# A change to a kernel

A Trainium2 kernel in raw Bass. Each change is traced through the code before it is run; then its result is given, and at the end why.

## The inputs

From the reference program:

~~~python
kernel_name = 'mk_rec_standalone_d1_rec_r8_160dc5'
~~~

The reference program's inputs, by name, type and shape:

~~~text
r_items: int32 [512, 50]
r_inputs: int32 [512, 50]
r_alias_inputs: int32 [512, 50]
L0_rec_item_features: float32 [12501, 128]
L0_rec_adj_row: int32 [150000]
L0_rec_adj_col: int32 [150000]
L0_rec_adj_val: float32 [150000]
L0_rec_emb: float32 [12501, 128]
L0_rec_w_1: float32 [256, 128]
L0_rec_w_2: float32 [128, 1]
L0_rec_glu1_w: float32 [128, 128]
L0_rec_glu1_b: float32 [128]
L0_rec_glu2_w: float32 [128, 128]
~~~

## The kernel

This version passes the check below. Parts that the changes do not touch are left out, as marked.

~~~python
from contextlib import ExitStack
import concourse.bass as bass
from concourse import mybir
ALU = mybir.AluOpType
ACT = mybir.ActivationFunctionType
AX_X = mybir.AxisListType.X
F32 = mybir.dt.float32
BF16 = mybir.dt.bfloat16
I32 = mybir.dt.int32
I16 = mybir.dt.int16
P = 128
W_K = 12.0
EPS = 1e-12
LAYERS = 2
def ge(eng, sem, value):
    if isinstance(value, int) and value <= 0:
        return
    eng.wait_ge(sem, value)
def recommender_program(nc, items, inputs, alias, features, adj_row, adj_col, adj_val, emb,
                        w_1, w_2, glu1_w, glu1_b, glu2_w, out):
    B, L = items.shape
    N, D = emb.shape
    E = adj_row.shape[0]
    BT = B // P
    BUCKET = 256
    NB = -(-N // BUCKET)
    ROWS = NB * BUCKET
    COLS = E // P
    TAIL = E - COLS * P
    C = 8
    CA = 5
    SG = 8
    GR = -(-(COLS + 1) // (C * SG))
    R = 4
    NK = -(-(SG * C * P + NB * (R - 1)) // (R * P))
    LC = NK * R
    GC = SG * C
    H = GC // 2
    SKIP = NK // 2 + 1
    RANK = 19
    BIG = float(2 ** 23)
    LAST = -(-(COLS + 1 - (GR - 1) * GC) // C)
    Q = 4
    ECOLS = (GR * SG + Q) * C
    assert GR % 2 == 1 and C == 8 and NB == 49 and 1 < LAST < SG and SG % Q == 0
    assert SG * C * P + NB * (R - 1) + SKIP * R <= (P - 1) * LC and LC == 2 * (SKIP * R - 2)
    T = 24
    NT = -(-((E + GR * NB * (R - 1) + NB * (P - 1)) // P) // T) * T
    NST = NT // T
    FAR = float(2 ** 20)
    SR, PR, LEAD = 8, 4, 4
    PACE, AHEAD = 8, 12
    assert NT <= N and NST % 2 == 0 and SG % Q == 0 and D == P and 0 < TAIL < P and T % SR == 0 and SR % PR == 0 and LEAD <= PR
    LOOP = 2 * min(NST // 2 - 1, L // 2, NB // 2)
    LG = 4
    NG = -(-L // LG)
    NR = 4
    NS = -(-N // 512)
    REM = N - (NS - 1) * 512
    assert 2 * NG >= NS
    TC = [T * (NST * n // 3) for n in range(4)]
    FITS = "a tile's offset is 256 times the buckets that begin at or before it, less one: 0 to ROWS - 256"
    assert T % 4 == 0 and max(TC[n + 1] - TC[n] for n in range(3)) <= 512
    with ExitStack() as ctx:
        def sb(name, shape, dt=F32):
            return ctx.enter_context(nc.sbuf_tensor(name, shape, dt))
        def sem(name):
            return ctx.enter_context(nc.semaphore(name))
        slots = nc.dram_tensor("sorted_edges", [NT * P // R, 2 * R], F32).ap()
        table1 = nc.dram_tensor("table1", [ROWS, D], F32).ap()
        combined = nc.dram_tensor("combined", [ROWS, D], F32).ap()
        acc = sb("acc", [P, ROWS])
        big = sb("big", [P, ROWS])
        ring = sb("ring", [P, 2 * L * D])
        at = [0]
        def carve(base, words, dt=F32):
            v = base[:, at[0]:at[0] + words]
            at[0] += words
            return v if dt == F32 else v.bitcast(dt)
        e_row = carve(big, ECOLS, I32)
        e_col = carve(big, ECOLS, I32)
        bkt_i = carve(big, ECOLS, I32)
        col_f = carve(big, ECOLS)
        pay = at[0]
        code = carve(big, ECOLS)
        e_val = carve(big, ECOLS)
        bkt = carve(big, ECOLS // 2, BF16)
        at_c = big[:, 0:Q * C * 2 * LC].rearrange("p (h t w n) -> p h t w n", h=Q, t=C, w=2)
        assert Q * C * 2 * LC <= 4 * ECOLS
        pays = big[:, pay:pay + 2 * ECOLS].rearrange("p (w e) -> p e w", w=2)
        block_at = carve(big, NK * P)
        iota_c = carve(big, LC * C // 2, BF16).rearrange("p (c t) -> p c t", t=C)
        hot_c = carve(big, Q * LC * C // 2, BF16).rearrange("p (h c t) -> p h c t", h=Q, t=C)
        pairs = carve(big, NB * (GC // 2 + 2) // 2, BF16).rearrange("p (b t) -> p b t", t=GC // 2 + 2)
        assert at[0] <= ROWS
        at[0] = 0
        tile_iota = carve(ring, NT)
        tile_ge = carve(ring, NT // 2, BF16)
        tally = ring[:, at[0]:at[0] + NB * GC].bitcast(BF16).rearrange("p (h b t) -> p h b t", h=2, t=GC)
        assert NB * GC <= Q * C * P
        at_p = carve(ring, Q * C * P).rearrange("p (h t n) -> p h t n", h=Q, t=C)
        begun = carve(ring, NK * P)
        gofs = carve(ring, GR * NB).rearrange("p (g b) -> p g b", g=GR)
        delta = carve(ring, GR * (NB + 1)).rearrange("p (g b) -> p g b", g=GR)
        dstep = carve(ring, GR * (NB + 1)).rearrange("p (g b) -> p g b", g=GR)
        hot_b = carve(ring, NB * GC // 2, BF16).rearrange("p (b t) -> p b t", t=GC)
        assert at[0] <= 2 * L * D
        sorted_rows = big[:, 0:-(-NT // P) * 2 * P].rearrange("p (m s w) -> p m s w", w=2, s=P)
        at[0] = 0
        m_lo = carve(ring, NT)
        m_val = carve(ring, NT)
        m_col = carve(ring, NT, I32)
        m_code = ring[:, at[0]:at[0] + NT].bitcast(I32)
        msg = carve(ring, 2 * T * D).rearrange("p (s d) -> p s d", d=D)
        onehot = carve(ring, SR * BUCKET).rearrange("p (s r) -> p s r", r=BUCKET)
        assert at[0] <= 2 * L * D
        at[0] = 0
        nh1 = carve(big, L * P)
        xT = carve(big, 2 * LG * P).rearrange("p (s n) -> p s n", s=2)
        ysum = carve(big, 2 * LG * P).rearrange("p (s n) -> p s n", s=2)
        nh2 = carve(big, 2 * LG * P).rearrange("p (s n) -> p s n", s=2)
        hsum = carve(big, 4 * D).rearrange("p (s d) -> p s d", s=4)
        hrow = carve(big, D)
        hsT = carve(big, P)
        bias2 = carve(big, P)
# ... lines 126 to 130 left out
        normed = carve(big, NR * 2 * D).rearrange("p (s q d) -> p s q d", s=NR, q=2)
        assert at[0] <= ROWS
        seq = ring[:, :].rearrange("p (h l d) -> p h l d", h=2, l=L)
        stage = sb("stage", [P, 4 * 512 * 2])
        ostage = stage[:, :].rearrange("p (s n) -> p s n", s=4)
# ... lines 136 to 142 left out
        iota_bc = sb("iota_bc", [P, NB, GC], BF16)
# ... lines 144 to 154 left out
        at[0] = 0
        counts = [carve(stage, GR * NB, dt).rearrange("p (g b) -> p g b", b=NB) for dt in (F32, I32, F32, F32)]
        gcnt, gpad_i, gpad, gcum = counts
        at[0] = 0
# ... lines 159 to 207 left out
        bank = [ctx.enter_context(nc.psum_tensor(f"bank{i}", [P, 512], F32)) for i in range(8)]
        row_p = bank[0][:, 0:P]
        row_c = bank[1][:, 0:LC]
        def in_bank(bt, k, q):
            return bank[q + (2 * (k % 2) if bt == 0 else 0)]
        def octv(b):
            return bank[b][:, 0:NB * C].rearrange("p (b t) -> p b t", t=C)
        def group_bank(g):
            return bank[4 + 2 * (g % 2)]
# ... lines 217 to 234 left out
        s_toff = sem("s_toff")
        s_oh = sem("s_oh")
        s_pre = sem("s_pre")
        s_rk = sem("s_rk")
# ... lines 239 to 241 left out
        s_valv = sem("s_valv")
        s_pm = sem("s_pm")
        s_bg = sem("s_bg")
        s_dst = sem("s_dst")
        s_to = sem("s_to")
        s_gev = sem("s_gev")
        s_sct = sem("s_sct")
        s_free = sem("s_free")
        s_mtr = sem("s_mtr")
        s_mtc = sem("s_mtc")
        s_mta = sem("s_mta")
        s_meta = sem("s_meta")
        s_mr = sem("s_mr")
        s_mrdy = sem("s_mrdy")
        s_iota = sem("s_iota")
        s_g = [sem(f"s_g{u}") for u in range(2 * T)]
        s_S = sem("s_S")
        s_mm = sem("s_mm")
        s_acc = sem("s_acc")
        s_t1 = sem("s_t1")
        s_t1a = sem("s_t1a")
        s_t1v = sem("s_t1v")
        s_t1w = sem("s_t1w")
        s_eld = sem("s_eld")
        s_fld = sem("s_fld")
# ... lines 267 to 310 left out
        GRP = 7
        assert NB % GRP == 0
        emb_full = N // P
        emb_rest = N - emb_full * P
# ... lines 315 to 317 left out
        acc_rows = acc[:, :].rearrange("p (g d) -> p g d", d=D)
        ring_rows = ring[:, 0:ROWS].rearrange("p (g d) -> p g d", d=D)
        @block.sync
        def _(sp):
            sp.wait_ge(s_init, 3)
            for n, (dst, src) in enumerate(((e_row, adj_row), (e_col, adj_col), (e_val, adj_val))):
                sp.dma_start(dst[:, 0:COLS], src[0:COLS * P].rearrange("(p t) -> p t", t=COLS)).then_inc(s_edge, 16)
                sp.dma_start(dst[0:TAIL, COLS:COLS + 1],
                             src[COLS * P:E].rearrange("(p t) -> p t", t=1)).then_inc(s_edge, 16)
            sp.wait_ge(s_blank, 2)
            sp.dma_start(slots.rearrange("(p x) w -> p (x w)", p=P), acc[:, 0:NT * 2]).then_inc(s_zero, 16)
            sp.wait_ge(s_free, GR + 3)
            lines = slots.rearrange("(j x) w -> j (x w)", x=P // R)
            full = NT // P
            sp.dma_start(big[:, 0:full * 2 * P].rearrange("p (m w) -> p m w", m=full),
                         lines[0:full * P, :].rearrange("(m p) w -> p m w", p=P)).then_inc(s_meta, 16)
            sp.dma_start(big[0:NT - full * P, full * 2 * P:(full + 1) * 2 * P], lines[full * P:NT, :]
                         ).then_inc(s_meta, 16)
            for r in range(NB // GRP):
                sp.wait_ge(s_t1a, (GRP * (r + 1) + 1) // 2)
                sp.wait_ge(s_t1v, (GRP * (r + 1)) // 2)
                a, b = 2 * GRP * r, 2 * GRP * (r + 1)
                sp.dma_start(tab[0][:, a:b, :], big_rows[:, a:b, :]).then_inc(s_t1w, 16)
            sp.wait_ge(s_t1w, 16 * (NB // GRP))
            sp.dma_start(big_rows[:, 0:emb_full, :],
                         emb[0:emb_full * P, :].rearrange("(g p) d -> p g d", p=P)).then_inc(s_eld, 16)
            sp.wait_ge(s_fz, 1)
            sp.dma_start(big_rows[0:emb_rest, emb_full, :], emb[emb_full * P:N, :]).then_inc(s_eld, 16)
            sp.wait_ge(s_ec, NB)
            sp.dma_start(big_rows[0:emb_rest, emb_full, :], features[emb_full * P:N, :]).then_inc(s_fld, 16)
            sp.dma_start(big_rows[:, 0:emb_full, :],
                         features[0:emb_full * P, :].rearrange("(g p) d -> p g d", p=P)).then_inc(s_fld, 16)
            for r in range(NB // GRP):
                sp.wait_ge(s_cmb, GRP * (r + 1))
                a, b = 2 * GRP * r, 2 * GRP * (r + 1)
                sp.dma_start(tab[1][:, a:b, :], ring_rows[:, a:b, :]).then_inc(s_cw, 16)
            for bt in range(BT):
                for q in range(-(-NS // 2)):
                    m = (-(-NS // 2)) * bt + q
                    sp.wait_ge(s_sca, m + 1)
                    if 2 * q + 1 < NS:
                        sp.wait_ge(s_scv, (NS // 2) * bt + q + 1)
                    a, b = 1024 * q, min(1024 * q + 1024, N)
                    sp.dma_start(out[bt * P:(bt + 1) * P, a:b], ostage[:, m % 4, 0:b - a]).then_inc(s_out[m % 4], 16)
            total = (-(-NS // 2)) * BT
            for i in range(4):
                sp.wait_ge(s_out[i], 16 * ((total - i + 3) // 4))
        @block.gpsimd
        def _(pool):
# ... lines 367 to 396 left out
            def opened(n, waits):
                pool.wait_ge(s_gate, n + 1)
                for s, v in waits:
                    ge(pool, s, v)
                pool.tensor_tensor(gate[:, 0:1], gate[:, 1:2], gate[:, 1:2], ALU.add).then_inc(s_gate, 1)
            def scatter(g, h):
                opened(g, [(s_gev, g + 3), (s_to, g + 2)])
                for k in range(NK):
                    pool.indirect_dma_start(slots, bass.IndirectOffsetOnAxis(block_to[:, h, k:k + 1], 0),
                                            moved[:, h, k * R:(k + 1) * R, :].rearrange("p r w -> p (r w)"), None,
                                            bounds_check=NT * P // R - 1, oob_is_err=False).then_inc(s_sct, 16)
                pool.wait_ge(s_free, g + 3)
                pool.wait_ge(s_sct, 16 * NK * (g + 1))
                pool.tensor_tensor(gate[:, 2:3], gate[:, 1:2], gate[:, 1:2], ALU.add).then_inc(s_free, 1)
# ... lines 411 to 416 left out
            def gather_step(layer, source, c, h):
                pool.wait_ge(s_mr, NST * layer + c + 1)
                for u in range(T):
                    s = h * T + u
                    if u % PACE == 0:
                        ge(pool, s_mm, NT * layer + T * c + u - AHEAD)
                    pool.indirect_dma_start(msg[:, s, :], None, source,
                                            bass.IndirectOffsetOnAxis(cring[:, s:s + 1], 0)).then_inc(s_g[s], 16)
            for layer, source in enumerate((emb, table1)):
                if layer:
# ... lines 427 to 440 left out
        def _(act):
# ... lines 442 to 450 left out
            act.wait_ge(s_wT, 3)
            act.copy(g1T[:, :], bank[5][:, 0:D]).then_inc(s_wTc, 1)
            act.copy(g2T[:, :], bank[5][:, D:2 * D]).then_inc(s_wTc, 1)
            act.copy(eT[:, :], bank[5][:, 2 * D:2 * D + L]).then_inc(s_wTc, 1)
            act.wait_ge(s_pos, 1)
            act.copy(posb[:, :], bank[6][:, 0:L]).then_inc(s_posc, 1)
            act.wait_ge(s_cst, 14)
            act.wait_ge(s_zero, 16)
            act.activation(acc[:, :], ones[:, 0:1].broadcast_to([P, ROWS]), ACT.Copy, scale=0.0).then_inc(s_az, 1)
            act.copy(row_p, iota_p[:, :]).then_inc(s_row, 1)
            def evacuate(g, h):
                act.wait_ge(s_free, g + 2)
                act.copy(moved[:, h, :, :].rearrange("p c w -> p w c"),
                         group_bank(h)[:, 0:2 * LC].rearrange("p (w c) -> p w c", w=2)).then_inc(s_gev, 1)
            def payloads(g, s, h):
                n, r = SG * g + s, s % Q
                act.wait_ge(s_hc, n + 1)
                act.wait_ge(s_pm, n + 1)
                act.copy(idle[:, r:r + 1], ones[:, 0:1])
                for t in range(CA):
                    if s == 1 and t == C // 4:
                        act.wait_ge(s_pm, SG * g + Q)
                        evacuate(g - 1, 1 - h)
                    for q, what in enumerate((code, e_val)):
                        last = act.activation(at_c[:, r, t, q, :], hot_c[:, r, :, t], ACT.Copy,
                                              scale=what[:, bass.ds(n * C + t, 1)])
                    last.then_inc(s_val, 1)
            with act.Fori(0, GR // 2) as i:
                for h in range(2):
                    for s in range(SG):
                        payloads(2 * i + h, s, h)
            for s in range(LAST):
                payloads(GR - 1, s, 0)
            act.wait_ge(s_pm, SG * (GR - 1) + LAST + Q)
            evacuate(GR - 1, 0)
            for m in range(-(-NT // P)):
                w = min(P, NT - P * m)
                act.wait_ge(s_mtr, m + 1)
                act.copy(m_val[:, m * P:m * P + w], bank[2 + m % 2][:, 0:w]).then_inc(s_mta, 1)
            def fetch(layer, c, h):
                ge(act, s_mm, NT * layer + T * (c - 1))
                act.copy(mlo[:, h * T:(h + 1) * T], m_lo[:, bass.ds(c * T, T)])
                act.copy(mval[:, h * T:(h + 1) * T], m_val[:, bass.ds(c * T, T)])
                act.copy(cring[:, h * T:(h + 1) * T], m_col[:, bass.ds(c * T, T)]).then_inc(s_mr, 1)
            act.wait_ge(s_to, GR + 1)
            act.copy(bank[7][:, 0:BUCKET], iota_r[:, :]).then_inc(s_iota, 1)
            act.wait_ge(s_mrdy, 1)
            act.wait_ge(s_mta, -(-NT // P))
            for c in range(2):
                fetch(0, c, c)
            with act.Fori(1, NST // 2) as i:
                for h in range(2):
                    fetch(0, 2 * i + h, h)
            for g in range(0, NB, 2):
                act.wait_ge(s_t1, g + 1)
                act.copy(big[:, 2 * D * g:2 * D * (g + 1)], bank[5][:, 0:2 * D]).then_inc(s_t1a, 1)
            for c in range(2):
                fetch(1, c, c)
            act.wait_ge(s_eld, 32)
            def emb_rows(c, h):
                act.wait_ge(s_eT, c + 1)
                act.copy(idle[:, h:h + 1], ones[:, 0:1])
                act.copy(gnr[:, h, :, :], big_rows[:, bass.ds(2 * c, 2), :]).then_inc(s_ec, 1)
            with act.Fori(0, LOOP // 2) as i:
                for h in range(2):
                    emb_rows(2 * i + h, h)
                    fetch(1, 2 * i + h + 2, h)
            for c in range(LOOP, max(NB, NST - 2)):
                if c < NB:
                    emb_rows(c, c % 2)
                if c + 2 < NST:
                    fetch(1, c + 2, c % 2)
            for g in range(NB):
                act.wait_ge(s_t2, g + 1)
                act.copy(acc[:, 2 * D * g:2 * D * (g + 1)], bank[5 + g % 2][:, 0:2 * D]).then_inc(s_g2r, 1)
            act.wait_ge(s_g2r, NB)
            for g in range(0, NB, 2):
# ... lines 528 to 542 left out
            def tanh_step(bt, k):
                m, w = NG * bt + k, min(LG, L - LG * k)
                act.wait_ge(s_z, m + 1)
                ge(act, s_y, NG * (bt - 1) + k + 1)
                for j in range(w):
                    l = LG * k + j
                    last = act.activation(nh1[:, l * P:(l + 1) * P], in_bank(bt, k, 1)[:, j * P:(j + 1) * P],
                                          ACT.Tanh, bias=posb[:, L - 1 - l:L - l])
                last.then_inc(s_th, 1)
            def read_in(bt, k):
                if bt >= BT:
                    return
                m, w = NG * bt + k, min(LG, L - LG * k)
                if k < NG:
                    act.wait_ge(s_x, m + 1)
                    ge(act, s_z, m - 1)
                    act.copy(xT[:, m % 2, 0:w * P], in_bank(bt, k, 0)[:, 0:w * P]).then_inc(s_xc, 1)
                if k:
                    tanh_step(bt, k - 1)
            for k in range(NG + 1):
                read_in(0, k)
            for w in range(BT + 1):
                for k in range(NG):
# ... lines 566 to 571 left out
                    if w and 2 * k < NS:
# ... lines 573 to 575 left out
                        ge(act, s_out[m % 4], 16 * (m // 4))
                        act.copy(ostage[:, m % 4, 0:n], bank[5][:, 0:n]).then_inc(s_sca, 1)
                read_in(w + 1, NG)
                if w < BT:
# ... lines 580 to 582 left out
        def _(dve):
            dve.memset(e_row[:, COLS:ECOLS], -1).then_inc(s_init, 1)
            dve.memset(e_col[:, COLS:ECOLS], 0).then_inc(s_init, 1)
            dve.memset(e_val[:, COLS:ECOLS], 0.0).then_inc(s_init, 1)
            dve.memset(carry[:, :, 0:1], 0.0)
            dve.memset(carry[:, :, 1:2], float(P))
            dve.memset(carry[:, :, 2:GC // 2 + 2], 1.0).then_inc(s_init, 1)
            chain = [0]
            def link(ins):
                chain[0] += 1
                ins.then_inc(s_v, 1)
                dve.wait_ge(s_v, chain[0])
            dve.wait_ge(s_edge, 96)
            dve.wait_ge(s_init, 4)
            link(dve.tensor_single_scalar(bkt_i, e_row, BUCKET.bit_length() - 1, ALU.arith_shift_right))
            link(dve.tensor_copy(bkt, bkt_i))
            dve.wait_ge(s_cst, 2)
            def count_group(g):
                dve.tensor_tensor(tally[:, g % 2, :, :], iota_bc[:, :, :],
                                  bkt[:, g * GC:(g + 1) * GC].unsqueeze(1).broadcast_to([P, NB, GC]),
                                  ALU.is_equal).then_inc(s_oh1, 1)
            count_group(0)
            count_group(1)
            for g in range(GR):
                dve.wait_ge(s_h, g + 1)
                dve.tensor_reduce(gcnt[:, g, :], group_bank(g)[:, 0:NB * C].rearrange("p (b t) -> p b t", t=C),
                                  AX_X, ALU.add).then_inc(s_red, 1)
                if g + 2 < GR:
                    count_group(g + 2)
            dve.wait_ge(s_red, GR)
            dve.wait_ge(s_cst, 14)
            link(dve.tensor_scalar(gpad_i[:, :, :], gcnt[:, :, :], float(R - 1), None, ALU.add))
            link(dve.tensor_single_scalar(gpad_i[:, :, :], gpad_i[:, :, :], -R, ALU.bitwise_and))
            link(dve.tensor_copy(gpad[:, :, :], gpad_i[:, :, :]))
            for g in range(GR):
                last = dve.tensor_tensor_scan(gcum[:, g, :], ones[:, 0:NB], gpad[:, g, :], 0.0, ALU.mult, ALU.add)
            link(last)
            dve.tensor_copy(lstart[:, 0:GR, NB:NB + 1], gcum[:, :, NB - 1:NB])
            link(dve.tensor_tensor(lstart[:, 0:GR, 0:NB], gcum[:, :, :], gpad[:, :, :], ALU.subtract))
            link(dve.tensor_reduce(tot[:, :], gpad[:, :, :].rearrange("p g b -> p b g"), AX_X, ALU.add))
            link(dve.tensor_scalar(toti[:, :], tot[:, :], float(P - 1), None, ALU.add))
            link(dve.tensor_single_scalar(toti2[:, :], toti[:, :], P.bit_length() - 1, ALU.arith_shift_right))
            link(dve.tensor_copy(ntile[:, :], toti2[:, :]))
            link(dve.tensor_tensor_scan(cum[:, :], ones[:, 0:NB], ntile[:, :], 0.0, ALU.mult, ALU.add))
            link(dve.tensor_tensor(start[:, :], cum[:, :], ntile[:, :], ALU.subtract))
            link(dve.tensor_scalar(gofs[:, 0, :], start[:, :], float(P), None, ALU.mult))
            for g in range(1, GR):
                link(dve.tensor_tensor(gofs[:, g, :], gofs[:, g - 1, :], gpad[:, g - 1, :], ALU.add))
            dve.memset(delta[:, :, NB:NB + 1], FAR)
            link(dve.tensor_tensor(delta[:, :, 0:NB], gofs[:, :, :], lstart[:, 0:GR, 0:NB], ALU.subtract))
            link(dve.tensor_scalar(delta[:, :, :], delta[:, :, :], 1.0 / R, None, ALU.mult))
            dve.tensor_copy(dstep[:, :, 0:1], delta[:, :, 0:1])
            dve.tensor_tensor(dstep[:, :, 1:NB + 1], delta[:, :, 1:NB + 1], delta[:, :, 0:NB], ALU.subtract).then_inc(s_ls, 1)
            link(dve.tensor_tensor_reduce(picked[0:NB, :], start[0:NB, :], ident[0:NB, 0:NB], 1.0, 0.0,
                                          ALU.mult, ALU.add, startc[0:NB, :]))
            dve.tensor_scalar(tile_ge[0:NB, :], tile_iota[0:NB, :], startc[0:NB, 0:1], None, ALU.is_ge).then_inc(s_tge, 1)
            dve.wait_ge(s_lc, 1)
            dve.tensor_copy(lscol[:, :], bank[5][0:NB + 1, 0:GR])
            dve.tensor_copy(dscol[:, :], bank[5][0:NB + 1, GR:2 * GR]).then_inc(s_lcc, 1)
            dve.wait_ge(s_tge, 2)
            for n in range(3):
                a, b = TC[n], TC[n + 1]
                dve.tensor_scalar(tile_off[0:1, a:b], bank[5 + n][0:1, 0:b - a], -1.0, float(BUCKET),
                                  ALU.add, ALU.mult).then_inc(s_toff, 1)
            link(dve.tensor_single_scalar(bkt_i, e_row, BUCKET - 1, ALU.bitwise_and))
            link(dve.tensor_scalar(col_f, e_col, 0.0, float(N - 1), ALU.max, ALU.min))
            link(dve.scalar_tensor_tensor(code, col_f, float(BUCKET), bkt_i, ALU.mult, ALU.add))
            link(dve.scalar_tensor_tensor(code, bkt, 0.0, code, ALU.is_ge, ALU.mult))
            def hot_columns(g, s, h):
                n, r = SG * g + s, s % Q
                dve.wait_ge(s_val, CA * n + CA)
                dve.tensor_tensor(hot_c[:, r, :, :], row_c.unsqueeze(2).broadcast_to([P, LC, C]),
                                  place_c[:, h, s * C:(s + 1) * C].unsqueeze(1).broadcast_to([P, LC, C]),
                                  ALU.is_equal).then_inc(s_hc, 1)
            def hot_partitions(g, s, h):
                n, r = SG * g + s, s % Q
                dve.wait_ge(s_pm, n + 1)
                dve.tensor_tensor(at_p[:, r, :, :], row_p.unsqueeze(1).broadcast_to([P, C, P]),
                                  place_p[:, h, s * C:(s + 1) * C].unsqueeze(2).broadcast_to([P, C, P]),
                                  ALU.is_equal).then_inc(s_hp, 1)
            def last_columns(g, s):
                n, r = SG * g + s, s % Q
                dve.wait_ge(s_hc, n + 1)
                dve.tensor_tensor(at_c[:, r, CA:C, :, :],
                                  hot_c[:, r, :, CA:C].rearrange("p n t -> p t n").unsqueeze(2).broadcast_to([P, C - CA, 2, LC]),
                                  pays[:, bass.ds(n * C + CA, C - CA), :].unsqueeze(3).broadcast_to([P, C - CA, 2, LC]),
                                  ALU.mult).then_inc(s_valv, 1)
            def hot_buckets(g):
                dve.tensor_tensor(hot_b[:, :, :], iota_bc[:, :, :],
                                  bkt[:, bass.ds(g * GC, GC)].unsqueeze(1).broadcast_to([P, NB, GC]),
                                  ALU.is_equal).then_inc(s_oh, 1)
            def edges_before(g):
                dve.wait_ge(s_pre, g + 1)
                dve.tensor_reduce(ahead[:, :], octv(5), AX_X, ALU.add).then_inc(s_rk, 1)
            def first_places(g):
                dve.wait_ge(s_rk, RANK * g + 1)
                dve.scalar_tensor_tensor(first[:, :], ahead[:, :], 1.0,
                                         lstart[:, bass.ds(g, 1), 0:NB].rearrange("p o b -> p (o b)"),
                                         ALU.add, ALU.add).then_inc(s_rk, 1)
            def first_rounded(g):
                dve.wait_ge(s_rk, RANK * g + 2)
                dve.tensor_scalar(round_1[:, :], first[:, :], 1.0 / P, BIG, ALU.mult, ALU.add).then_inc(s_rk, 1)
            def first_high(g):
                dve.wait_ge(s_rk, RANK * g + 3)
                dve.tensor_scalar(pairs[:, :, 0:1], round_1[:, :].unsqueeze(2), BIG, None, ALU.subtract).then_inc(s_rk, 1)
            def first_low(g):
                dve.wait_ge(s_rk, RANK * g + 4)
                dve.scalar_tensor_tensor(pairs[:, :, 1:2], pairs[:, :, 0:1], -float(P), first[:, :].unsqueeze(2),
                                         ALU.mult, ALU.add).then_inc(s_rk, 1)
            def pair_counts(g):
                dve.tensor_tensor(pairs[:, :, 2:H + 2], hot_b[:, :, 0:H], hot_b[:, :, H:GC], ALU.add).then_inc(s_rk, 1)
            def lane_scan(g):
                dve.wait_ge(s_rk, RANK * g + 6)
                dve.tensor_tensor_scan(summed[:, :, :].rearrange("p b t -> p (b t)"),
                                       carry[:, :, :].rearrange("p b t -> p (b t)"),
                                       pairs[:, :, :].rearrange("p b t -> p (b t)"), 0.0, ALU.mult, ALU.add
                                       ).then_inc(s_rk, 1)
            def second_of_pair(g):
                dve.wait_ge(s_rk, RANK * g + 7)
                dve.tensor_tensor(lane[:, :, H:GC], summed[:, :, 2:H + 2], hot_b[:, :, H:GC], ALU.mult).then_inc(s_rk, 1)
            def first_of_pair(g):
                dve.tensor_tensor(lane[:, :, 0:H], summed[:, :, 2:H + 2], hot_b[:, :, H:GC], ALU.subtract).then_inc(s_rk, 1)
            def own_bucket(g):
                dve.wait_ge(s_rk, RANK * g + 9)
                dve.tensor_tensor(lane[:, :, 0:H], lane[:, :, 0:H], hot_b[:, :, 0:H], ALU.mult).then_inc(s_rk, 1)
            def fold(g, step):
                rows = (49, 25, 13, 7, 4, 2, 1)
                half, skip = rows[step] // 2, rows[step + 1]
                dve.wait_ge(s_rk, RANK * g + 10 + step)
                if skip > 1:
                    last = dve.tensor_tensor(lane[:, 0:half, :], lane[:, 0:half, :],
                                             lane[:, skip:skip + half, :], ALU.add)
                else:
                    last = dve.tensor_tensor(posf[:, :], lane[:, 0, :], lane[:, 1, :], ALU.add)
                last.then_inc(s_rk, 1)
            def place_rounded(g):
                dve.wait_ge(s_rk, RANK * g + 16)
                dve.tensor_scalar(round_2[:, :], posf[:, :], (1.0 / LC) * (1.0 + 2.0 ** -16), BIG, ALU.mult, ALU.add
                                  ).then_inc(s_rk, 1)
            def place_partition(g, h):
                dve.wait_ge(s_rk, RANK * g + 17)
                dve.tensor_scalar(place_p[:, h, :], round_2[:, :], BIG, float(LC), ALU.subtract, ALU.mult
                                  ).then_inc(s_rk, 1)
            def place_column(g, h):
                dve.wait_ge(s_rk, RANK * g + 18)
                dve.tensor_tensor(place_c[:, h, :], posf[:, :], place_p[:, h, :], ALU.subtract).then_inc(s_rk, 1)
            def begun_buckets(g):
                dve.tensor_copy(dsnow[:, :], dscol[:, bass.ds(g, 1)])
                dve.tensor_scalar(begun[0:NB + 1, :], block_at[0:NB + 1, :], lscol[:, bass.ds(g, 1)], None,
                                  ALU.is_ge).then_inc(s_bg, 1)
            def targets(g, h):
                dve.wait_ge(s_dst, g + 2)
                dve.wait_ge(s_free, g + 2)
                dve.tensor_tensor(block_to[:, h, :], bank[7][:, 0:NK], block_id[:, :], ALU.add).then_inc(s_to, 1)
# ... lines 737 to 775 left out
                        lane_scan(g + 1)
                    elif s == 5:
                        fold(g + 1, 1)
                    elif s == 6:
                        fold(g + 1, 4)
                    elif s == 7:
                        place_partition(g + 1, 1 - h)
                        place_column(g + 1, 1 - h)
            dve.wait_ge(s_lcc, 1)
            dve.tensor_copy(row_c, iota_c[:, :, 0]).then_inc(s_row, 1)
            dve.wait_ge(s_row, 2)
            dve.sem_inc(s_val, Q * CA)
            hot_buckets(0)
            edges_before(0)
            first_places(0)
            first_rounded(0)
            first_high(0)
            first_low(0)
            pair_counts(0)
            lane_scan(0)
            second_of_pair(0)
            first_of_pair(0)
            own_bucket(0)
            for step in range(6):
                fold(0, step)
# ... lines 801 to 803 left out
            with dve.Fori(0, GR // 2) as i:
                for h in range(2):
                    sort_group(2 * i + h, h)
            dve.wait_ge(s_rk, RANK * GR)
            for s in range(LAST):
                hot_columns(GR - 1, s, 0)
                hot_partitions(GR - 1, s, 0)
                last_columns(GR - 1, s)
                if s == 0:
                    targets(GR - 2, 1)
                    begun_buckets(GR - 1)
            targets(GR - 1, 0)
            for m in range(-(-NT // P)):
                w = min(P, NT - P * m)
                dve.wait_ge(s_mtr, m + 1)
                dve.tensor_copy(m_code[:, m * P:m * P + w], bank[m % 2][:, 0:w]).then_inc(s_mtc, 1)
            dve.wait_ge(s_mtc, -(-NT // P))
            dve.tensor_single_scalar(m_col, m_code, BUCKET.bit_length() - 1, ALU.arith_shift_right)
            link(dve.tensor_single_scalar(m_code, m_code, BUCKET - 1, ALU.bitwise_and))
            dve.tensor_copy(m_lo, m_code).then_inc(s_mrdy, 1)
            def one_hot(layer, it, u):
                dve.wait_ge(s_g[u], 16 * ((NST // 2) * layer + it + 1))
                dve.tensor_scalar(onehot[:, u % SR, :], bank[7][:, 0:BUCKET], mlo[:, u:u + 1], mval[:, u:u + 1],
                                  ALU.is_equal, ALU.mult).then_inc(s_S, 1)
            def session_inputs():
                dve.wait_ge(s_sess, 48)
                dve.tensor_copy(al_f[:, :, :], al_i[:, :, :])
                link(dve.tensor_copy(it_f[:, :, :], it_i[:, :, :]))
                link(dve.tensor_scalar(it_n[:, :, :], it_f[:, :, :], 0.0, float(N), ALU.is_lt, ALU.mult))
                link(dve.tensor_tensor(it_f[:, :, :], it_f[:, :, :], it_n[:, :, :], ALU.add))
                link(dve.tensor_scalar(it_n[:, :, :], it_f[:, :, :], 0.0, float(N - 1), ALU.max, ALU.min))
                link(dve.tensor_scalar(mask[:, :, :], in_i[:, :, :], 0.0, None, ALU.not_equal))
                link(dve.tensor_reduce(mcnt[:, :], mask[:, :, :], AX_X, ALU.add))
                link(dve.reciprocal(mrec[:, :], mcnt[:, :]))
                for bt in range(BT):
                    link(dve.tensor_scalar(maskn[:, bt, :], mask[:, bt, :], mrec[:, bt:bt + 1], None, ALU.mult))
            def session_rows(l, v):
                dve.wait_ge(s_v, v + l)
                for bt in range(BT):
                    last = dve.scalar_tensor_tensor(junkl[:, bt, :], iota_l[:, :], al_f[:, bt, bass.ds(l, 1)],
                                                    it_n[:, bt, :], ALU.is_equal, ALU.mult,
                                                    accum_out=sidf[:, bass.ds(l, 1), bt])
                last.then_inc(s_v, 1)
            def add_embeddings(c, h):
                dve.wait_ge(s_eT, c + 3)
                dve.wait_ge(s_acc, NT + T * (c + 1) + 1)
                dve.tensor_tensor(acc[:, bass.ds(2 * D * c, 2 * D)], acc[:, bass.ds(2 * D * c, 2 * D)],
                                  bank[5 + h][:, 0:2 * D], ALU.add).then_inc(s_ea, 1)
            def round_step(layer, c, it, h, last=False):
# ... lines 853 to 855 left out
                for u in range(T):
# ... lines 857 to 860 left out
                    if layer and u == 0:
                        dve.wait_ge(s_ea, c + 2 if not isinstance(c, int) else min(c, NB) + 2)
                    dve.tensor_tensor(acc[:, bass.ds(off, BUCKET)], acc[:, bass.ds(off, BUCKET)],
                                      bank[u % PR][:, 0:BUCKET], ALU.add).then_inc(s_acc, 1)
                    if not last or u + LEAD < T:
                        one_hot(layer, it + (1 if h == 1 and u + LEAD >= T else 0), (h * T + u + LEAD) % (2 * T))
# ... lines 867 to 897 left out
            for g in range(NB):
                cols = slice(2 * D * g, 2 * D * (g + 1))
                dve.wait_ge(s_g2r, g + 1)
                dve.scalar_tensor_tensor(ring[:, cols], acc[:, cols], 1.0 / (LAYERS + 1), big[:, cols],
                                         ALU.mult, ALU.add).then_inc(s_cmb, 1)
            v2 = chain[0]
            dve.wait_ge(s_cmb, NB)
# ... lines 905 to 914 left out
            dve.wait_ge(s_nrm, 1)
            dve.tensor_scalar(ginv[:, :], ginv[:, :], EPS, None, ALU.max).then_inc(s_gi, 1)
            dve.wait_ge(s_gi, 1)
            dve.reciprocal(ginv[:, :], ginv[:, :]).then_inc(s_gi, 1)
            dve.wait_ge(s_gi, 2)
            dve.tensor_scalar(ginv2[:, :], ginv[:, :], 1.0 / (LAYERS + 1), None, ALU.mult).then_inc(s_gi, 1)
            for g in range(NB):
                dve.wait_ge(s_gnT, g + 1)
                dve.tensor_copy(acc[:, 2 * D * g:2 * D * (g + 1)], bank[5 + g % 2][:, 0:2 * D]).then_inc(s_gnc, 1)
            dve.wait_ge(s_cw, 16 * (NB // GRP))
            def read_in(bt, k):
                if bt >= BT or k == NG:
                    return
                dve.wait_ge(s_sq[bt % 2 * NG + k], 16 * (NST + min(LG, L - LG * k) * (bt // 2 + 1)))
                dve.wait_ge(s_v, chain[0])
                for l in range(LG * k, min(L, LG * k + LG)):
# ... lines 931 to 947 left out
            def weigh(bt, k):
                m, w = NG * bt + k, min(LG, L - LG * k)
                dve.wait_ge(s_bt, m + 1)
                dve.tensor_tensor(beta[:, LG * k:LG * k + w], bank[(4, 7)[m % 2]][:, 0:w],
                                  mask[:, bt, LG * k:LG * k + w], ALU.mult).then_inc(s_bm, 1)
                dve.wait_ge(s_bm, m + 1)
                for l in range(LG * k, LG * k + w):
# ... lines 955 to 966 left out
            for w in range(BT + 1):
# ... lines 968 to 973 left out
                for k in range(NG):
                    if w < BT:
# ... lines 976 to 978 left out
                        dve.tensor_tensor(ysum[:, m % 2, 0:n * P].rearrange("p (l n) -> p l n", n=P),
                                          bank[2 + m % 2][:, 0:n * P].rearrange("p (l n) -> p l n", n=P),
                                          bias2[:, :].unsqueeze(1).broadcast_to([P, n, P]), ALU.add).then_inc(s_ya, 1)
                    if w and k == 0:
                        dve.wait_ge(s_sT, w)
# ... lines 984 to 992 left out
                if w < BT:
# ... lines 994 to 999 left out
                    dve.wait_ge(s_sn, 5 * w + 2)
                    dve.tensor_scalar(rown[:, 2:3], rown[:, 1:2], EPS, None, ALU.max).then_inc(s_sn, 1)
                    dve.wait_ge(s_sn, 5 * w + 3)
                    dve.reciprocal(rown[:, 3:4], rown[:, 2:3]).then_inc(s_sn, 1)
                    dve.wait_ge(s_sn, 5 * w + 4)
                    dve.tensor_scalar(sess[:, 1, :], junk[:, :], rown[:, 3:4], W_K, ALU.mult, ALU.mult).then_inc(s_sn, 1)
        @block.tensor
        def _(pe):
# ... lines 1008 to 1034 left out
            def edges_before(g):
                pe.wait_ge(s_oh, g + 1)
                for s in range(SG):
                    last = pe.matmul(octv(5), lower[:, :], hot_b[:, :, s * C:(s + 1) * C],
                                     start=(s == 0), stop=(s == SG - 1))
                last.then_inc(s_pre, 1)
            def permute(g, s, h, steps):
                n, r = SG * g + s, s % Q
                if s == 0:
                    pe.wait_ge(s_gev, g + 1)
                pe.wait_ge(s_hp, n + 1)
                for t in range(C):
                    if t < CA:
                        pe.wait_ge(s_val, Q * CA + CA * n + t + 1)
                    elif t == CA:
                        pe.wait_ge(s_valv, n + 1)
                    last = pe.matmul(group_bank(h)[:, 0:2 * LC], at_p[:, r, t, :],
                                     at_c[:, r, t, :, :].rearrange("p w c -> p (w c)"),
                                     start=(s == 0 and t == 0), stop=(s == steps - 1 and t == C - 1))
                last.then_inc(s_pm, 1)
            def bucket_steps(g):
                pe.wait_ge(s_bg, g + 1)
                for k in range(NK):
                    last = pe.matmul(bank[7][:, k:k + 1], begun[0:NB + 1, k * P:(k + 1) * P], dsnow[:, :],
                                     start=True, stop=True)
                last.then_inc(s_dst, 1)
# ... lines 1061 to 1067 left out
                for h in range(2):
                    g = 2 * i + h
                    for s in range(SG):
                        permute(g, s, h, SG)
                        if s == 0:
                            edges_before(g + 1)
                        elif s == 4:
                            bucket_steps(g)
            for s in range(LAST):
                permute(GR - 1, s, 0, LAST)
                if s == 0:
                    bucket_steps(GR - 1)
            pe.wait_ge(s_meta, 32)
            for m in range(-(-NT // P)):
                w = min(P, NT - P * m)
                ge(pe, s_mtc, m - 1)
                ge(pe, s_mta, m - 1)
                for q in range(2):
                    last = pe.transpose(bank[2 * q + m % 2][:, 0:w], sorted_rows[0:w, m, :, q], ident[0:w, 0:w])
                last.then_inc(s_mtr, 1)
            def transpose_embeddings(c, h):
                pe.wait_ge(s_ec, c + 1)
                pe.wait_ge(s_ea, c + 1)
                for q in range(2):
                    last = pe.transpose(bank[5 + h][:, q * D:(q + 1) * D], gnr[:, h, q, :], ident[:, :])
                last.then_inc(s_eT, 1)
            def products(layer, c, h):
                for u in range(T):
                    j = NT * layer + T * c + u
                    pe.wait_ge(s_S, j + 1)
                    pe.matmul(bank[u % PR][:, 0:BUCKET], msg[:, h * T + u, :], onehot[:, u % SR, :],
                              start=True, stop=True).then_inc(s_mm, 1)
            for layer in range(LAYERS):
# ... lines 1101 to 1134 left out
            def first_product(bt, k):
                m, w = NG * bt + k, min(LG, L - LG * k)
                pe.wait_ge(s_xc, m + 1)
                ge(pe, s_th, m if bt else m - 1)
                pe.matmul(in_bank(bt, k, 1)[:, 0:w * P], w1b[:, :], xT[:, m % 2, 0:w * P], start=True, stop=True).then_inc(s_z, 1)
            def rows_in(bt, k):
                if bt >= BT:
                    return
                m, w = NG * bt + k, min(LG, L - LG * k)
                pe.wait_ge(s_sq[bt % 2 * NG + k], 16 * (NST + w * (bt // 2 + 1)))
                ge(pe, s_xc, m if bt else m - 1)
                for j in range(w):
                    last = pe.transpose(in_bank(bt, k, 0)[:, j * P:(j + 1) * P], seq[:, bt % 2, LG * k + j, :], ident[:, :])
                last.then_inc(s_x, 1)
            def read_out(bt, k):
                m, w = NG * bt + k, min(LG, L - LG * k)
                pe.wait_ge(s_sg, m + 1)
                ge(pe, s_bm, m - 1)
                for j in range(w):
                    last = pe.matmul(bank[(4, 7)[m % 2]][:, j:j + 1], nh2[:, m % 2, j * P:(j + 1) * P], w2c[:, :],
                                     start=True, stop=True)
                last.then_inc(s_bt, 1)
            def scores(bt, n):
                if bt < 0 or n >= NS:
                    return
                w = 512 if n < NS - 1 else REM
                if n % 2:
                    ge(pe, s_scv, (NS // 2) * bt + n // 2)
                else:
                    ge(pe, s_sca, (-(-NS // 2)) * bt + n // 2)
                pe.matmul(bank[5 + n % 2][:, 0:w], selT[:, :], acc[:, 512 * n:512 * n + w],
                          start=True, stop=True).then_inc(s_sc, 1)
# ... lines 1167 to 1205 left out
_INS = ["r_items", "r_inputs", "r_alias_inputs", "L0_rec_item_features", "L0_rec_adj_row", "L0_rec_adj_col",
        "L0_rec_adj_val", "L0_rec_emb", "L0_rec_w_1", "L0_rec_w_2", "L0_rec_glu1_w", "L0_rec_glu1_b", "L0_rec_glu2_w"]
def kernel(**inputs):
# ... lines 1209 to 1214 left out
    for name in _INS:
        a = _np.ascontiguousarray(inputs[name])
        arrays[f"in_{name}"] = a
        args.append(nc.dram_tensor(f"in_{name}", a.shape, _mybir.dt.from_np(a.dtype), kind="ExternalInput").ap())
    shape = (inputs["r_items"].shape[0], inputs["L0_rec_emb"].shape[0])
    args.append(nc.dram_tensor("scores", shape, _mybir.dt.float32, kind="ExternalOutput").ap())
# ... lines 1221 to 1224 left out
~~~

## The check

Each version is built for the chip and then run in the instruction-level simulator with its race detector on. The run must end, and the outputs must be finite and agree with the reference within bounds. A version can fail by a data race, a semaphore race, a deadlock, NaN or inf, wrong values, a read of memory that it has not written, or a refusal by the build. The simulator fills memory that was never written with NaN and refuses most reads of bytes that still belong to an earlier tile.

## Change 1, to the kernel above

~~~diff
--- before.py
+++ after.py
@@ -28,7 +28,7 @@
     COLS = E // P
     TAIL = E - COLS * P
     C = 8
-    CA = 5
+    CA = 6
     SG = 8
     GR = -(-(COLS + 1) // (C * SG))
     R = 4
@@ -110,7 +110,8 @@
         m_lo = carve(ring, NT)
         m_val = carve(ring, NT)
         m_col = carve(ring, NT, I32)
-        m_code = ring[:, at[0]:at[0] + NT].bitcast(I32)
+        m_code = ring[:, at[0] + 2 * T * D - NT:at[0] + 2 * T * D].bitcast(I32)
+        assert 2 * T * D - NT >= T * D
         msg = carve(ring, 2 * T * D).rearrange("p (s d) -> p s d", d=D)
         onehot = carve(ring, SR * BUCKET).rearrange("p (s r) -> p s r", r=BUCKET)
         assert at[0] <= 2 * L * D
@@ -251,6 +252,7 @@
         s_mtc = sem("s_mtc")
         s_mta = sem("s_mta")
         s_meta = sem("s_meta")
+        s_meta0 = sem("s_meta0")
         s_mr = sem("s_mr")
         s_mrdy = sem("s_mrdy")
         s_iota = sem("s_iota")
@@ -329,8 +331,9 @@
             sp.wait_ge(s_free, GR + 3)
             lines = slots.rearrange("(j x) w -> j (x w)", x=P // R)
             full = NT // P
-            sp.dma_start(big[:, 0:full * 2 * P].rearrange("p (m w) -> p m w", m=full),
-                         lines[0:full * P, :].rearrange("(m p) w -> p m w", p=P)).then_inc(s_meta, 16)
+            sp.dma_start(big[:, 0:2 * P], lines[0:P, :]).then_inc(s_meta0, 16)
+            sp.dma_start(big[:, 2 * P:full * 2 * P].rearrange("p (m w) -> p m w", m=full - 1),
+                         lines[P:full * P, :].rearrange("(m p) w -> p m w", p=P)).then_inc(s_meta, 16)
             sp.dma_start(big[0:NT - full * P, full * 2 * P:(full + 1) * 2 * P], lines[full * P:NT, :]
                          ).then_inc(s_meta, 16)
             for r in range(NB // GRP):
@@ -483,10 +486,6 @@
                 payloads(GR - 1, s, 0)
             act.wait_ge(s_pm, SG * (GR - 1) + LAST + Q)
             evacuate(GR - 1, 0)
-            for m in range(-(-NT // P)):
-                w = min(P, NT - P * m)
-                act.wait_ge(s_mtr, m + 1)
-                act.copy(m_val[:, m * P:m * P + w], bank[2 + m % 2][:, 0:w]).then_inc(s_mta, 1)
             def fetch(layer, c, h):
                 ge(act, s_mm, NT * layer + T * (c - 1))
                 act.copy(mlo[:, h * T:(h + 1) * T], m_lo[:, bass.ds(c * T, T)])
@@ -494,10 +493,17 @@
                 act.copy(cring[:, h * T:(h + 1) * T], m_col[:, bass.ds(c * T, T)]).then_inc(s_mr, 1)
             act.wait_ge(s_to, GR + 1)
             act.copy(bank[7][:, 0:BUCKET], iota_r[:, :]).then_inc(s_iota, 1)
-            act.wait_ge(s_mrdy, 1)
+            for m in range(-(-NT // P)):
+                w = min(P, NT - P * m)
+                act.wait_ge(s_mtr, m + 1)
+                act.copy(m_val[:, m * P:m * P + w], bank[2 + m % 2][:, 0:w]).then_inc(s_mta, 1)
+                if m == 0:
+                    act.wait_ge(s_mrdy, 1)
+                    act.wait_ge(s_mta, 1)
+                    fetch(0, 0, 0)
+            act.wait_ge(s_mrdy, 2)
             act.wait_ge(s_mta, -(-NT // P))
-            for c in range(2):
-                fetch(0, c, c)
+            fetch(0, 1, 1)
             with act.Fori(1, NST // 2) as i:
                 for h in range(2):
                     fetch(0, 2 * i + h, h)
@@ -597,6 +603,10 @@
             link(dve.tensor_single_scalar(bkt_i, e_row, BUCKET.bit_length() - 1, ALU.arith_shift_right))
             link(dve.tensor_copy(bkt, bkt_i))
             dve.wait_ge(s_cst, 2)
+            def hot_buckets(g):
+                dve.tensor_tensor(hot_b[:, :, :], iota_bc[:, :, :],
+                                  bkt[:, bass.ds(g * GC, GC)].unsqueeze(1).broadcast_to([P, NB, GC]),
+                                  ALU.is_equal).then_inc(s_oh, 1)
             def count_group(g):
                 dve.tensor_tensor(tally[:, g % 2, :, :], iota_bc[:, :, :],
                                   bkt[:, g * GC:(g + 1) * GC].unsqueeze(1).broadcast_to([P, NB, GC]),
@@ -636,6 +646,11 @@
             link(dve.tensor_tensor_reduce(picked[0:NB, :], start[0:NB, :], ident[0:NB, 0:NB], 1.0, 0.0,
                                           ALU.mult, ALU.add, startc[0:NB, :]))
             dve.tensor_scalar(tile_ge[0:NB, :], tile_iota[0:NB, :], startc[0:NB, 0:1], None, ALU.is_ge).then_inc(s_tge, 1)
+            link(dve.tensor_single_scalar(bkt_i, e_row, BUCKET - 1, ALU.bitwise_and))
+            link(dve.tensor_scalar(col_f, e_col, 0.0, float(N - 1), ALU.max, ALU.min))
+            link(dve.scalar_tensor_tensor(code, col_f, float(BUCKET), bkt_i, ALU.mult, ALU.add))
+            link(dve.scalar_tensor_tensor(code, bkt, 0.0, code, ALU.is_ge, ALU.mult))
+            hot_buckets(0)
             dve.wait_ge(s_lc, 1)
             dve.tensor_copy(lscol[:, :], bank[5][0:NB + 1, 0:GR])
             dve.tensor_copy(dscol[:, :], bank[5][0:NB + 1, GR:2 * GR]).then_inc(s_lcc, 1)
@@ -644,10 +659,6 @@
                 a, b = TC[n], TC[n + 1]
                 dve.tensor_scalar(tile_off[0:1, a:b], bank[5 + n][0:1, 0:b - a], -1.0, float(BUCKET),
                                   ALU.add, ALU.mult).then_inc(s_toff, 1)
-            link(dve.tensor_single_scalar(bkt_i, e_row, BUCKET - 1, ALU.bitwise_and))
-            link(dve.tensor_scalar(col_f, e_col, 0.0, float(N - 1), ALU.max, ALU.min))
-            link(dve.scalar_tensor_tensor(code, col_f, float(BUCKET), bkt_i, ALU.mult, ALU.add))
-            link(dve.scalar_tensor_tensor(code, bkt, 0.0, code, ALU.is_ge, ALU.mult))
             def hot_columns(g, s, h):
                 n, r = SG * g + s, s % Q
                 dve.wait_ge(s_val, CA * n + CA)
@@ -667,10 +678,6 @@
                                   hot_c[:, r, :, CA:C].rearrange("p n t -> p t n").unsqueeze(2).broadcast_to([P, C - CA, 2, LC]),
                                   pays[:, bass.ds(n * C + CA, C - CA), :].unsqueeze(3).broadcast_to([P, C - CA, 2, LC]),
                                   ALU.mult).then_inc(s_valv, 1)
-            def hot_buckets(g):
-                dve.tensor_tensor(hot_b[:, :, :], iota_bc[:, :, :],
-                                  bkt[:, bass.ds(g * GC, GC)].unsqueeze(1).broadcast_to([P, NB, GC]),
-                                  ALU.is_equal).then_inc(s_oh, 1)
             def edges_before(g):
                 dve.wait_ge(s_pre, g + 1)
                 dve.tensor_reduce(ahead[:, :], octv(5), AX_X, ALU.add).then_inc(s_rk, 1)
@@ -785,7 +792,6 @@
             dve.tensor_copy(row_c, iota_c[:, :, 0]).then_inc(s_row, 1)
             dve.wait_ge(s_row, 2)
             dve.sem_inc(s_val, Q * CA)
-            hot_buckets(0)
             edges_before(0)
             first_places(0)
             first_rounded(0)
@@ -813,14 +819,18 @@
                     targets(GR - 2, 1)
                     begun_buckets(GR - 1)
             targets(GR - 1, 0)
+            def decode(a, b, n):
+                dve.wait_ge(s_mtc, n)
+                dve.tensor_single_scalar(m_col[:, a:b], m_code[:, a:b], BUCKET.bit_length() - 1, ALU.arith_shift_right)
+                link(dve.tensor_single_scalar(m_code[:, a:b], m_code[:, a:b], BUCKET - 1, ALU.bitwise_and))
+                dve.tensor_copy(m_lo[:, a:b], m_code[:, a:b]).then_inc(s_mrdy, 1)
             for m in range(-(-NT // P)):
                 w = min(P, NT - P * m)
                 dve.wait_ge(s_mtr, m + 1)
                 dve.tensor_copy(m_code[:, m * P:m * P + w], bank[m % 2][:, 0:w]).then_inc(s_mtc, 1)
-            dve.wait_ge(s_mtc, -(-NT // P))
-            dve.tensor_single_scalar(m_col, m_code, BUCKET.bit_length() - 1, ALU.arith_shift_right)
-            link(dve.tensor_single_scalar(m_code, m_code, BUCKET - 1, ALU.bitwise_and))
-            dve.tensor_copy(m_lo, m_code).then_inc(s_mrdy, 1)
+                if m == 0:
+                    decode(0, T, 1)
+            decode(T, NT, -(-NT // P))
             def one_hot(layer, it, u):
                 dve.wait_ge(s_g[u], 16 * ((NST // 2) * layer + it + 1))
                 dve.tensor_scalar(onehot[:, u % SR, :], bank[7][:, 0:BUCKET], mlo[:, u:u + 1], mval[:, u:u + 1],
@@ -1077,8 +1087,10 @@
                 permute(GR - 1, s, 0, LAST)
                 if s == 0:
                     bucket_steps(GR - 1)
-            pe.wait_ge(s_meta, 32)
+            pe.wait_ge(s_meta0, 16)
             for m in range(-(-NT // P)):
+                if m == 1:
+                    pe.wait_ge(s_meta, 32)
                 w = min(P, NT - P * m)
                 ge(pe, s_mtc, m - 1)
                 ge(pe, s_mta, m - 1)
~~~

### Trace

1. The diff, hunk by hunk.
- `CA = 6`: the ACT/DVE split of each step's payload columns, with the counts on `s_val`.
- `m_code`: moved from the first NT words of `msg` to its last NT words.
- New `s_meta0`. The sp load of `sorted_rows` is split into block 0 and blocks 1 to full-1.
- ACT: the `m_val` copies move after the `s_iota` copy, `fetch(0, 0, 0)` goes inside at m == 0, and `s_mrdy` now counts to 2.
- DVE: `bkt_i`, `col_f`, `code` and `hot_buckets(0)` move ahead of `dve.wait_ge(s_lc, 1)`.
- DVE: `decode(0, T, 1)`, then `decode(T, NT, ...)`.
- PE: waits `s_meta0` 16, and `s_meta` 32 from m == 1.

2. `CA = 6`. DVE seeds `s_val` with `Q * CA` = 24. ACT adds 6 per step.
- `hot_columns` at n=0 waits for 6, at n=3 for 24 (both seeded). At n=4 it waits for 30, so payload step 0 has finished with slot 0.
- PE at n=0, t=0 waits for 25 and at t=5 for 30. At t == 6 it waits `s_valv`, which follows `last_columns` writing `CA:C` = 6 to 7.
- In `payloads`, `t == C // 4` is t=2, still inside range(6).
- All printed uses scale with CA. Part of `sort_group` is left out.

3. `m_code`. T=24 and D=128, so `msg` has 6144 words. Three `TC` ranges of at most 512 bound NT to 1536, so the assert 6144 - NT >= 3072 holds. Does the early gather overwrite `m_code`? Gather c=0 writes slots 0 to 23, the first 3072 words. Slots 24 to 47 belong to c=1, which waits `s_mr` 2. That comes from `fetch(0, 1, 1)`, after `act.wait_ge(s_mrdy, 2)`, the last read of `m_code`. `onehot` lies beyond `msg`. Closed.

4. Metadata load. Block 0 is `big[:, 0:256]`, filled under `s_meta0`; PE waits for its full 16 before transpose m=0. The other two DMAs give `s_meta` 32, waited at m == 1. Both loads stay behind `s_free` GR + 3. The shapes match: 256 words per partition from `lines[0:P, :]`, and (full-1) blocks for the rest. Closed.

5. `decode`. The first trip waits `s_mtc` 1, writes `m_col[:, 0:24]`, masks `m_code` in place under `link`, and writes `m_lo`, raising `s_mrdy` to 1. The second covers 24 to NT after all copies. ACT's early fetch reads only columns 0 to 23, after `s_mrdy` 1 and `s_mta` 1. Could ACT and DVE block each other? ACT at m=0 waits on DVE's decode, which needs only PE's transpose 0. PE at m=2 waits `s_mta` 1, which the m=0 copy gives before the fetch. ACT's `s_to` GR + 1 wait comes from `targets(GR - 1, 0)`, which precedes DVE's metadata copies. No cycle.

6. The early fetch and banks 2 and 3. Transposes write banks `2 * q + m % 2`; ACT reads `bank[2 + m % 2]`. Afterwards `products(0, 0, 0)` writes `bank[u % PR]`, so u=2 writes bank 2 and u=3 bank 3. Are ACT's last two `m_val` copies ordered before those matmuls?
- With M blocks, PE's last wait is `ge(pe, s_mta, m - 1)` at m=M-1, which covers only M-2 copies.
- The product waits `s_S`, raised by `one_hot`, which waits `s_g[u]`, which follows gather c=0, which waits `s_mr` 1.
- Before, `s_mr` 1 came after `act.wait_ge(s_mta, -(-NT // P))`. Now it comes after copy 0 only; copies 1 to M-1 follow it on ACT.
- DVE's own copies from banks 0 and 1 stay ordered, since `one_hot` follows them and the `s_mtc` wait on DVE.

So no printed wait puts ACT's copies M-2 and M-1 before PE's writes to banks 2 and 3. The layer-loop preambles on PE and DVE are left out and could hold one. The Trainium skill's PSUM page says two engines on one bank and quadrant collide and nothing arbitrates.

7. The moved payload preparation. `code`, `col_f` and `bkt_i` use loaded edges and keep their links. `bkt_i` was already consumed by the linked `bkt` copy. `at_c` overlays the edge arrays, but ACT writes it only after `s_hc`, later on DVE. Closed for `big`.

8. The moved `hot_buckets(0)`. Its inputs `bkt` and `iota_bc` are ready, and `hot_b` is carved apart from `tally` (3136 words within `at_p`'s 4096) and from `delta`. What did its old position guard? `s_oh` 1 releases PE's `edges_before(0)`, which writes `octv(5)`, columns 0 to 391 of bank 5.
- DVE reads bank 5 for `lscol` and `dscol`, then after `dve.wait_ge(s_tge, 2)` reads `bank[5 + n][0:1, 0:b - a]` into `tile_off`.
- Before, `hot_buckets(0)` stood behind these reads on DVE, so `s_oh` 1 implied they were past.
- Now `s_oh` is raised before `dve.wait_ge(s_lc, 1)`. PE needs `s_lc` and the tile counts to be produced first, but once the counts are in bank 5, PE's printed `pe.wait_ge(s_oh, g + 1)` is already satisfied.

With g=0, the first matmul has `start=(s == 0)` and overwrites row 0 of bank 5 while DVE may be reading `tile_off`'s first part. Only a PE wait on `s_toff` before `edges_before(0)` would close it. The lines around PE's first call are left out, so that wait is neither seen nor excluded. `s_pre` protects the opposite direction only.

9. Weighing. Steps 2 to 5 close. Steps 6 and 8 each drop an ordering that a printed semaphore chain used to carry, and no printed wait replaces either. The bank 5 conflict is met first: PE's `edges_before(0)` against DVE's `tile_off` reads. The conflict in banks 2 and 3 between ACT's last `m_val` copies and products 2 and 3 is the second. Wrong values could accompany either one. The forecast is a data race in PSUM, with the left-out PE and DVE preambles as the remaining doubt.

Verdict before the run: it fails with a data race (chance of passing: 24 in 100).

### Result

The version failed with a data race.

~~~text
PsumBankConflict: PSUM bank conflict (core 0): PE WRITE(bank2) and the earlier Activation READ(bank2) both use PSUM bank 2, partitions 0-31, and nothing orders them: the earlier instruction is Activation instruction #1960 and engine PE is only synchronized with Activation instructions through #1959.
Prior Instruction I-10566 : ACT TensorCopy wait:S[s_mtr]>=9 out=[dt.float32@ring_set+2272:[[12800, 128], [1, 128]]] in=[dt.float32@bank2_set:[[512, 128], [1, 128]]]  update:S[s_mta]++1
Current Instruction I-19027 :  PE Matmult wait:S[s_S]>=3 out=[dt.float32@bank2_set:[[512, 128], [1, 256]]] in=[dt.float32@ring_set+10400:[[12800, 128], [1, 256]], dt.float32@ring_set+4000:[[12800, 128], [1, 128]]] start_tensor_calc=True stop_tensor_calc=True tile_size=(128, 128) tile_position=(0, 0)  update:S[s_mm]++1
~~~

## Trying a fix

Step 6 found it: PE's Matmult with `s_S>=3`, product u=2, writes bank 2, while ACT's TensorCopy with `s_mtr>=9`, the m=8 `m_val` copy, reads it. Offset 2272 gives NT=1248 and ten blocks, so PE's last wait, `s_mta` 8, stops at m=7. The m=9 copy leaves bank 3 open alike.

~~~diff
--- before.py
+++ after.py
@@ -1098,4 +1098,5 @@
                     last = pe.transpose(bank[2 * q + m % 2][:, 0:w], sorted_rows[0:w, m, :, q], ident[0:w, 0:w])
                 last.then_inc(s_mtr, 1)
+            pe.wait_ge(s_mta, -(-NT // P))
             def transpose_embeddings(c, h):
                 pe.wait_ge(s_ec, c + 1)
~~~

PE now passes all ten ACT copies before any product, which covers banks 2 and 3; banks 0 and 1 stay covered by `s_mtc` ahead of `one_hot`. No cycle arises: the copies need only the transposes already issued and DVE's first decode. The early fetch stays. The run got past `edges_before(0)`, so the bank 5 order likely rests on a left-out wait. Left-out lines and later stages, which this run did not reach, are the remaining risk. Chance of passing: 88 in 100.

The patched version passed the check.

The pass confirms that the order in banks 2 and 3 was all that the check missed; the patched version was not run on a chip. The patch cures the fault and keeps the change. It gives up the overlap of products 0 and 1 with ACT's last copies; a wait before product 2 would keep it. "the copies need only" omits `act.wait_ge(s_to, GR + 1)`, already met by `targets(GR - 1, 0)`. The left-out wait for bank 5 was a guess.

## Why change 1 failed

The Trainium skill's PSUM page gives the rule: two engines on one bank and quadrant collide, and nothing arbitrates. Before the change, `act.wait_ge(s_mta, -(-NT // P))` stood ahead of `fetch(0, 0, 0)`, so the gather, `one_hot` and `s_S` carried the end of every copy to PE. On a chip, an overlap could corrupt `m_val` or raise `PSUM_COLLISION`; whether its timing makes them overlap was not run.

The trace in hindsight. Step 6 decided it, and its doubt about the left-out preambles is settled: none ordered the pair.

Step 9 is false in "The bank 5 conflict is met first": the message reports bank 2. Step 8's doubt was no fault for the check, since the patched version passes with `hot_buckets(0)` still ahead of `dve.wait_ge(s_lc, 1)` and nothing added for bank 5. A left-out wait likely orders it. Step 8's "Only a PE wait on `s_toff`" is too narrow: a PE wait for `s_row` 2, which DVE helps raise after those reads, would close it too.

To carry over. When a consumer's first fetch is moved ahead of a producer loop's end, list every access whose completion the old full-count wait carried to the next user of the same bank or buffer, and check that some wait still orders each one. The loop's lagged waits (here `m - 1`) leave the last trips open, so those need an order of their own.
